# A change to a kernel

A Trainium2 kernel in raw Bass. Each change is traced through the code before it is run; then its result is given, and at the end why.

## The inputs

From the reference program:

~~~python
kernel_name = 'mk_gnn_resnorm_d4_gnn_r32_c24c62'
~~~

The reference program's inputs, by name, type and shape:

~~~text
x: float32 [50000, 128]
src: int32 [25000]
dst: int32 [25000]
edge_weight1: float32 [25000, 1]
node_vec: float32 [50000]
L0_gnn_W: float32 [128, 128]
L0_gnn_att: float32 [1, 8, 32]
L1_gnn_fc11_w: float32 [128, 128]
L1_gnn_fc11_b: float32 [128]
L1_gnn_fc12_w: float32 [128, 128]
L1_gnn_fc12_b: float32 [128]
L1_gnn_fc13_w: float32 [128, 128]
L1_gnn_fc13_b: float32 [128]
L1_gnn_conv1_w: float32 [128, 128]
L1_gnn_conv1_b: float32 [128]
L1_gnn_fc21_w: float32 [128, 128]
L1_gnn_fc21_b: float32 [128]
L1_gnn_fc22_w: float32 [128, 128]
L1_gnn_fc22_b: float32 [128]
L1_gnn_fc23_w: float32 [128, 128]
L1_gnn_fc23_b: float32 [128]
L1_gnn_conv2_w: float32 [128, 128]
L1_gnn_conv2_b: float32 [128]
L2_gnn_Wq: float32 [128, 128]
L2_gnn_Wk: float32 [128, 128]
L2_gnn_Wv: float32 [128, 128]
L2_gnn_Wo: float32 [128, 128]
L2_gnn_bo: float32 [128]
L2_gnn_Wf1: float32 [128, 512]
L2_gnn_bf1: float32 [512]
L2_gnn_Wf2: float32 [512, 128]
L2_gnn_bf2: float32 [128]
L2_gnn_g1: float32 [128]
L2_gnn_b1: float32 [128]
L2_gnn_g2: float32 [128]
L2_gnn_b2: float32 [128]
L3_gnn_Ws0: float32 [128, 128]
L3_gnn_Wn0: float32 [128, 128]
L3_gnn_b0: float32 [128]
L3_gnn_Ws1: float32 [128, 128]
L3_gnn_Wn1: float32 [128, 128]
L3_gnn_b1: float32 [128]
L3_gnn_Ws2: float32 [128, 128]
L3_gnn_Wn2: float32 [128, 128]
L3_gnn_b2: float32 [128]
~~~

## The kernel

This version passes the check below. Parts that the changes do not touch are left out, as marked.

~~~python
from contextlib import ExitStack, contextmanager
import concourse.bass as bass
from concourse import mybir
ALU = mybir.AluOpType
ACT = mybir.ActivationFunctionType
F32 = mybir.dt.float32
F16 = mybir.dt.float16
I32 = mybir.dt.int32
P = 128
D = 128
N = 50000
E = 25000
TB = 4
BLK = TB * P
NODE_BLOCKS = -(-N // BLK)
NPAD = NODE_BLOCKS * BLK
# ... lines 17 to 43 left out
def run_blocks(eng, blocks, body, unroll=2):
    first = 4
    for b in range(first):
        body(b, b % unroll, b // unroll)
    rounds = (blocks - first) // unroll
    with eng.Fori(0, rounds) as i:
        for s in range(unroll):
            body(i * unroll + (first + s), s, i + first // unroll)
    for b in range(first + rounds * unroll, blocks):
        body(b, b % unroll, b // unroll)
def back(lag, b, s, turn, unroll=4):
    return b - lag, (s - lag) % unroll, turn - 1 if s < lag else turn
def later(b, lag=2):
    return not isinstance(b, int) or b >= lag
def block_rows(table, b):
    return table[bass.ds(b * BLK, BLK), :].rearrange("(p j) c -> p j c", j=TB)
def as_row(v):
    return v.rearrange("(a c) -> a c", a=1)
def setup(nc, k, x, src, dst, edge_w, node_vec, w):
    R = len(k.vec_names)
    with phase(nc, "setup") as (sb, ps, sem):
# ... lines 65 to 139 left out
        def _(pool):
# ... lines 141 to 150 left out
            def gather_nv(b, s, turn):
                pool.wait_ge(staged, b + 1)
                pool.nop(nofuse=True)
# ... lines 154 to 156 left out
            run_blocks(pool, EDGE_BLOCKS, gather_nv)
# ... lines 158 to 181 left out
        def _(dve):
# ... lines 183 to 219 left out
            for i, (a, b) in enumerate((("fc11_b", "conv1_b"), ("fc21_b", "conv2_b"))):
                a, b = k.vec_names.index(a), k.vec_names.index(b)
                dve.tensor_tensor(k.bsum[:, i:i + 1], k.vec[:, a:a + 1], k.vec[:, b:b + 1], ALU.add).then_inc(sums, 1)
# ... lines 223 to 238 left out
            run_blocks(dve, EDGE_BLOCKS, keep)
# ... lines 240 to 243 left out
def sort_edges(nc, k, which):
    pay, key_dram, out = k.payload[which], k.key_dram[which], k.sorted_dram[which]
    with phase(nc, f"sort{which}") as (sb, ps, sem):
# ... lines 247 to 265 left out
        total = ps("total", [P, 512])
# ... lines 267 to 278 left out
        def _(sp):
# ... lines 280 to 283 left out
            run_blocks(sp, EDGE_BLOCKS, load_rows)
# ... lines 285 to 290 left out
        def _(dve):
# ... lines 292 to 303 left out
            run_blocks(dve, EDGE_BLOCKS, count)
            dve.wait_ge(counted, TILES)
            dve.tensor_copy(counts[:, :], total[:, 0:NCOL]).then_inc(step, 1)
# ... lines 307 to 309 left out
            dve.tensor_tensor_scan(col_sum[:, 1:NCOL + 1], k.ones[:, 0:NCOL], sums[:, 0, 0:NCOL], 0.0, ALU.mult, ALU.add).then_inc(step, 1)
            dve.wait_ge(step, 3)
            dve.tensor_tensor(start[:, :], sums[:, 1, 0:NCOL], col_sum[:, 0:NCOL], ALU.add).then_inc(step, 1)
            def stage(b, s):
                dve.tensor_copy(key_now[:, s, :], pay[:, bass.ds(b * TB, TB), 0]).then_inc(keys_staged, 1)
            def place_block(b, s, turn):
# ... lines 316 to 336 left out
                dve.scalar_tensor_tensor(place[:, s, :], found[:, s, :], 1.0, rank[:, s, :], ALU.add, ALU.add).then_inc(cargo_ready, 1)
                dve.tensor_copy(cargo[:, s, :, :], pay[:, bass.ds(b * TB, TB), :]).then_inc(cargo_ready, 1)
            run_blocks(dve, EDGE_BLOCKS, place_block)
        @block.tensor
        def _(pe):
            def count(b, s, turn):
                for j in range(TB):
                    pe.wait_ge(onehots, b * (2 * TB) + 2 * (j + 1))
                    pe.matmul(total[:, 0:NCOL], oh_part[:, s, j, :], oh_col[:, s, j, :],
                              start=isinstance(b, int) and b == 0 and j == 0, stop=False, skip_group_check=True).then_inc(counted, 1)
            run_blocks(pe, EDGE_BLOCKS, count)
# ... lines 348 to 351 left out
            pe.matmul(total[:, 0:NCOL], k.ident[:, :], start[:, :], start=True, stop=False, skip_group_check=True).then_inc(added, 1)
            def place_block(b, s, turn):
                for j in range(TB):
# ... lines 355 to 359 left out
                    pe.matmul(total[:, 0:NCOL], oh_part[:, s, j, :], oh_col[:, s, j, :], start=False, stop=False,
# ... lines 361 to 365 left out
            run_blocks(pe, EDGE_BLOCKS, place_block)
        @block.scalar
        def _(act):
            def keep(b, s, turn):
                for j in range(TB):
# ... lines 371 to 373 left out
                    act.copy(base[:, j % 2, :], total[:, 0:NCOL]).then_inc(base_ready, 1)
                    act.wait_ge(turned_ok, b * TB + (j + 1))
                    act.copy(oh_turned[:, j % 2, :], turned[:, j % 2, 0:P]).then_inc(turned_kept, 1)
            run_blocks(act, EDGE_BLOCKS, keep)
        @block.gpsimd
        def _(pool):
            def send(b, s, turn):
                pool.wait_ge(cargo_ready, b * 2 + 2)
                pool.nop(nofuse=True)
# ... lines 383 to 385 left out
            run_blocks(pool, EDGE_BLOCKS, send)
# ... lines 387 to 389 left out
def sorted_lists(nc, k, which):
    table = k.sorted_dram[which]
    with phase(nc, f"lists{which}") as (sb, ps, sem):
# ... lines 393 to 404 left out
        def _(sp):
            for i in range(3):
                first = (1, 0, 2)[i]
                sp.dma_start(words[:, i, :, :, :].rearrange("t h p w -> t h (p w)"),
                             table[first:first + EPAD, :].rearrange("(h t p) w -> t h (p w)", h=2, p=P)).then_inc(loaded, 16)
# ... lines 410 to 418 left out
        def _(dve):
# ... lines 420 to 431 left out
            dve.tensor_tensor(idx[:, 2], diff[:, :, :], spare[:, :, :], ALU.add).then_inc(step, 1)
# ... lines 433 to 455 left out
def scatter_add_rows(pool, target, rows, index, done):
    for j in range(TB):
        pool.indirect_dma_start(out=target, out_offset=bass.IndirectOffsetOnAxis(ap=index[:, j:j + 1], axis=0),
                                in_=rows[:, j * D:(j + 1) * D], in_offset=None, bounds_check=ROWS - 1, oob_is_err=True,
                                compute_op=ALU.add).then_inc(done, 16)
def edge_pool_program(pool, gathers, end_index, target, y, stage, sems):
    index_ready, rows_used, rows_in, y_ready, sent = sems
    END = len(gathers)
    def gather(b, s, count):
        if later(b):
            pool.wait_ge(rows_used, b - 1)
        for i, (_, index, _) in enumerate(gathers):
# ... lines 468 to 470 left out
        pool.nop(nofuse=True)
        for i, (source, _, rows) in enumerate(gathers):
            gather_rows(pool, source, rows[:, s, :], stage[:, s, i, :], rows_in[s])
    def scatter(b, s, turn, count):
# ... lines 475 to 479 left out
        pool.nop(nofuse=True)
        scatter_add_rows(pool, target, y[:, s, :], stage[:, s, END, :], sent[s])
# ... lines 482 to 489 left out
    with pool.Fori(0, pairs) as i:
# ... lines 491 to 500 left out
def attend_layer0(nc, k, x):
    target = k.table[0]
    with phase(nc, "layer0") as (sb, ps, sem):
# ... lines 504 to 517 left out
        inv_done, out_done, turned_out = sem("inv_done"), sem("out_done"), sem("turned_out")
# ... lines 519 to 521 left out
        def _(pool):
            edge_pool_program(pool, [(x, k.at_key[0], xs_rows), (x, k.at_other[0], xd_rows)], k.at_end[0], target, y, stage,
                              (index_ready, rows_used, rows_in, y_ready, sent))
        @block.sync
        def _(sp):
            def load(b, s, turn):
# ... lines 528 to 532 left out
            run_blocks(sp, EDGE_BLOCKS, load)
        @block.tensor
        def _(pe):
# ... lines 536 to 551 left out
            def turn_out(b, s):
# ... lines 553 to 557 left out
                ins.then_inc(turned_out, 1)
# ... lines 559 to 562 left out
            run_blocks(pe, EDGE_BLOCKS, both)
            turn_out(EDGE_BLOCKS - 1, (EDGE_BLOCKS - 1) % 2)
        @block.scalar
        def _(act):
            def keep_y(b, s, turn):
                act.wait_ge(turned_out, b + 1)
# ... lines 569 to 571 left out
            def body(b, s, turn):
# ... lines 573 to 581 left out
                if later(b, 1):
                    keep_y(b - 1, 1 - s, turn if s else turn - 1)
            run_blocks(act, EDGE_BLOCKS, body)
            keep_y(EDGE_BLOCKS - 1, (EDGE_BLOCKS - 1) % 2, (EDGE_BLOCKS - 1) // 2)
        @block.vector
        def _(dve):
            def body(b, s, turn):
# ... lines 589 to 605 left out
                first = isinstance(b, int) and b == 0
                dve.tensor_tensor_scan(asum[:, s, :], same[:, s, :], alpha[:, :], 0.0 if first else asum[:, 1 - s, BLK - 1:BLK],
                                       ALU.mult, ALU.add).then_inc(asum_done, 1)
                dve.wait_ge(msg_done, b + 1)
                dve.tensor_tensor_scan(osum[:, s, :], same[:, s, :], msg[:, :], 0.0 if first else osum[:, 1 - s, BLK - 1:BLK],
                                       ALU.mult, ALU.add).then_inc(osum_done, 1)
# ... lines 612 to 617 left out
                if later(b):
                    dve.wait_ge(turned_out, b - 1)
                dve.scalar_tensor_tensor(out[:, s, :], inv[:, :], 1e-16, osum[:, s, :], ALU.add, ALU.mult).then_inc(out_done, 1)
            run_blocks(dve, EDGE_BLOCKS, body)
        block.__exit__(None, None, None)
def aggregate(nc, k, title, source, target, weight, relu, mean):
    with phase(nc, title) as (sb, ps, sem):
# ... lines 625 to 628 left out
        msg, total = sb("msg", [P, 2, BLK]), sb("total", [P, 2, BLK])
# ... lines 630 to 634 left out
        msg_done, total_done, multiplied = sem("msg_done"), sem("total_done"), sem("multiplied")
        ones_set, count_done, inv_done, avg_done = sem("ones_set"), sem("count_done"), sem("inv_done"), sem("avg_done")
        sums, sums_done = (avg, avg_done) if mean else (total, total_done)
# ... lines 638 to 641 left out
        def _(pool):
            edge_pool_program(pool, [(source, k.at_other[1], rows)], k.at_end[1], target, y, stage,
                              (index_ready, rows_used, rows_in, y_ready, sent))
        @block.sync
        def _(sp):
            def load(b, s, turn):
# ... lines 648 to 653 left out
            run_blocks(sp, EDGE_BLOCKS, load)
        @block.tensor
        def _(pe):
            def body(b, s, turn):
# ... lines 658 to 668 left out
                ins.then_inc(multiplied, 1)
            run_blocks(pe, EDGE_BLOCKS, body)
        @block.scalar
        def _(act):
            def body(b, s, turn):
                act.wait_ge(multiplied, b + 1)
# ... lines 675 to 677 left out
            run_blocks(act, EDGE_BLOCKS, body)
        @block.vector
        def _(dve):
            if mean:
                dve.memset(ones[:, :], 1.0).then_inc(ones_set, 1)
                dve.wait_ge(ones_set, 1)
            def body(b, s, turn):
                first = isinstance(b, int) and b == 0
                dve.wait_ge(rows_used, b + 1)
                dve.wait_ge(lines_in[s], turn * (16 * lines) + 16 * lines)
                if later(b):
                    dve.wait_ge(total_done, b - 1)
                if mean:
                    if relu:
                        dve.tensor_scalar(msg[:, s, :], p_x[:, s, :], 0.0, None, ALU.max).then_inc(msg_done, 1)
                    else:
                        dve.tensor_copy(msg[:, s, :], p_x[:, s, :]).then_inc(msg_done, 1)
                elif relu:
                    dve.scalar_tensor_tensor(msg[:, s, :], p_x[:, s, :], 0.0, wrow[:, s, :], ALU.max, ALU.mult).then_inc(msg_done, 1)
                else:
                    dve.tensor_tensor(msg[:, s, :], p_x[:, s, :], wrow[:, s, :], ALU.mult).then_inc(msg_done, 1)
                if mean:
                    if later(b, 1):
                        dve.wait_ge(inv_done, b)
                        dve.wait_ge(count_done, b)
                    dve.tensor_tensor_scan(count[:, s, :], same[:, s, :], ones[:, :], 0.0 if first else count[:, 1 - s, BLK - 1:BLK],
                                           ALU.mult, ALU.add).then_inc(count_done, 1)
                dve.wait_ge(msg_done, b + 1)
                if later(b, 1):
                    dve.wait_ge(total_done, b)
                if later(b):
                    dve.wait_ge(multiplied, b - 1)
                dve.tensor_tensor_scan(total[:, s, :], same[:, s, :], msg[:, s, :], 0.0 if first else total[:, 1 - s, BLK - 1:BLK],
                                       ALU.mult, ALU.add).then_inc(total_done, 1)
                if mean:
                    dve.wait_ge(count_done, b + 1)
                    if later(b, 1):
                        dve.wait_ge(avg_done, b)
                    dve.reciprocal(inv[:, :], count[:, s, :]).then_inc(inv_done, 1)
                    dve.wait_ge(inv_done, b + 1)
                    dve.wait_ge(total_done, b + 1)
# ... lines 719 to 724 stand in the diff
            return sb(name, [P, 2, BLK])
        xs_rows, xd_rows, xs, xd, same, y, out = (two(n) for n in ("xs_rows", "xd_rows", "xs", "xd", "same", "y", "out"))
        vs, vd, ssum, osum = (two(n) for n in ("vs", "vd", "ssum", "osum"))
        stage = sb("stage", [P, 2, 3, TB], I32)
        def one(name):
            return sb(name, [P, BLK])
        kd, dot1, dot0, self_score, reset, best = (one(n) for n in ("kd", "dot1", "dot0", "self_score", "reset", "best"))
        neg_self, weights, keep_w, pv, gv, vsum, den, inv, norm = (one(n) for n in ("neg_self", "weights", "keep_w", "pv", "gv", "vsum", "den", "inv", "norm"))
        top = sb("top", [P, 2, BLK + 1])
        gap = sb("gap", [P, 3, BLK])
        ex = sb("ex", [P, 3, BLK])
        p_s, p_d, p_qs, p_kd, p_qd, p_vs, p_vd, p_y = (ps(n, [P, 512]) for n in ("p_s", "p_d", "p_qs", "p_kd", "p_qd", "p_vs", "p_vd", "p_y"))
        index_ready, rows_used, y_ready = sem("index_ready"), sem("rows_used"), sem("y_ready")
        rows_in, sent, lines_in = ([sem(f"{n}{s}") for s in range(2)] for n in ("rows_in", "sent", "lines_in"))
        x_ready, qk_done, v_done, kd_ready, v_ready = sem("x_ready"), sem("qk_done"), sem("v_done"), sem("kd_ready"), sem("v_ready")
        dots_done, scored, self_ready = sem("dots_done"), sem("scored"), sem("self_ready")
        den_done, inv_done, norm_done = sem("den_done"), sem("inv_done"), sem("norm_done")
        step, out_done, multiplied, gaps_done, ex_done = sem("step"), sem("out_done"), sem("multiplied"), sem("gaps_done"), sem("ex_done")
        block = nc.Block()
        block.__enter__()
        @block.gpsimd
        def _(pool):
            edge_pool_program(pool, [(source, k.at_other[1], xs_rows), (source, k.at_key[1], xd_rows)], k.at_end[1], target, y, stage,
                              (index_ready, rows_used, rows_in, y_ready, sent))
        @block.sync
        def _(sp):
            def load(b, s, turn):
                if later(b):
                    sp.wait_ge(out_done, b - 1)
                sp.dma_start(same[:, s, :], as_row(k.same_dram[1][bass.ds(b * BLK, BLK)]).to_broadcast([P, BLK])).then_inc(lines_in[s], 16)
            run_blocks(sp, EDGE_BLOCKS, load)
        @block.tensor
        def _(pe):
            def products(b, s, turn):
                pe.wait_ge(rows_in[s], turn * (32 * TB) + 32 * TB)
                if later(b, 1):
                    pe.wait_ge(gaps_done, b)
                for rows, out_ in ((xs_rows, p_s), (xd_rows, p_d)):
# ... lines 763 to 772 left out
                pe.matmul(p_vd[:, :], k.W["Wv"], xd[:, s, :], start=True, stop=True).then_inc(v_done, 1)
# ... lines 774 to 776 left out
            def project(b, s):
# ... lines 778 to 782 left out
                ins.then_inc(multiplied, 1)
# ... lines 784 to 787 left out
            run_blocks(pe, EDGE_BLOCKS, both)
            project(EDGE_BLOCKS - 1, (EDGE_BLOCKS - 1) % 2)
        @block.scalar
        def _(act):
            def keep_y(b, s, turn):
                act.wait_ge(multiplied, b + 1)
# ... lines 794 to 796 left out
            def body(b, s, turn):
                act.wait_ge(rows_used, b + 1)
                if later(b):
                    act.wait_ge(v_done, b - 1)
# ... lines 801 to 806 left out
                act.wait_ge(v_done, b + 1)
# ... lines 808 to 819 left out
                if later(b, 1):
                    keep_y(b - 1, 1 - s, turn if s else turn - 1)
            run_blocks(act, EDGE_BLOCKS, body)
            keep_y(EDGE_BLOCKS - 1, (EDGE_BLOCKS - 1) % 2, (EDGE_BLOCKS - 1) // 2)
        @block.vector
        def _(dve):
# ... lines 826 to 832 left out
            def finish(b, s):
# ... lines 834 to 838 left out
                if later(b):
                    dve.wait_ge(multiplied, b - 1)
                dve.tensor_tensor(out[:, s, :], norm[:, :], vd[:, s, :], ALU.subtract).then_inc(out_done, 1)
            def body(b, s, turn):
                first = isinstance(b, int) and b == 0
# ... lines 844 to 859 left out
                if not first:
# ... lines 861 to 864 left out
                did(dve.tensor_tensor_scan(top[:, s, 1:BLK + 1], reset[:, :], best[:, :], top[:, s, 0:1], ALU.add, ALU.max))
# ... lines 866 to 874 left out
                if not first:
# ... lines 876 to 886 left out
                did(dve.tensor_tensor_scan(ssum[:, s, :], keep_w[:, :], weights[:, :], 0.0 if first else ssum[:, 1 - s, BLK - 1:BLK],
                                           ALU.mult, ALU.add))
                settle()
                did(dve.tensor_tensor_scan(osum[:, s, :], keep_w[:, :], vsum[:, :], 0.0 if first else osum[:, 1 - s, BLK - 1:BLK],
                                           ALU.mult, ALU.add))
                dve.tensor_scalar(den[:, :], ssum[:, s, :], 1e-8, None, ALU.add).then_inc(den_done, 1)
                assert n == STEPS, n
            run_blocks(dve, EDGE_BLOCKS, body)
# ... lines 895 to 898 left out
def node_pass(nc, k, title, a_table, u, b_table=None, store=None, dense=None, residual=None, target=None):
# ... lines 900 to 902 left out
    with phase(nc, title) as (sb, ps, sem):
# ... lines 904 to 907 left out
        ut, gate, prod, ot, yo = (sb(n, [P, 2, BLK]) for n in ("ut", "gate", "prod", "ot", "yo"))
        p_t = ps("p_t", [P, 2, 512])
        p_m = [ps(f"p_m{i}", [P, 512]) for i in range(3 if gated else 1)]
        p_o = ps("p_o", [P, 2, 512])
        a_in, b_in = ([sem(f"{n}{s}") for s in range(4)] for n in ("a_in", "b_in"))
        v_done, stats_done, aggr_done, shift_done, rstd_done, u_done = (sem(n) for n in ("v_done", "stats_done", "aggr_done", "shift_done", "rstd_done", "u_done"))
        u_stored, y_stored = ([sem(f"{n}{s}") for s in range(2)] for n in ("u_stored", "y_stored"))
        turned, ut_ready, multiplied, gate_ready, prod_done, ot_done, turned_out, y_done = (
            sem(n) for n in ("turned", "ut_ready", "multiplied", "gate_ready", "prod_done", "ot_done", "turned_out", "y_done"))
        v = v if u == "norm_sum" else a
        a_used = {"norm": u_done, "norm_sum": v_done, "relu": turned}[u]
        last = NODE_BLOCKS - 1
# ... lines 920 to 924 left out
        def _(sp):
            def load(b, s, turn):
                if later(b, 4):
                    sp.wait_ge(a_used, b - 3)
                sp.dma_start(a[:, s, :].rearrange("p (j c) -> p j c", j=TB), block_rows(a_table, b)).then_inc(a_in[s], 16)
                if b_table is not None:
                    if later(b, 4):
                        sp.wait_ge(y_done if residual is not None else v_done, b - 3)
                    sp.dma_start(bb[:, s, :].rearrange("p (j c) -> p j c", j=TB), block_rows(b_table, b)).then_inc(b_in[s], 16)
            run_blocks(sp, NODE_BLOCKS, load, unroll=4)
        @block.gpsimd
        def _(pool):
            def rstd_of(b, s):
                pool.wait_ge(aggr_done, b * TB + TB)
                if later(b):
                    pool.wait_ge(u_done, b - 1)
                pool.tensor_tensor(shifted[:, s, :], mv[:, s, :, 1], k.eps[:, :], ALU.add).then_inc(shift_done, 1)
                pool.wait_ge(shift_done, b + 1)
                pool.tensor_tensor(rstd[:, s, :], shifted[:, s, :], k.neg_half[:, :], ALU.pow).then_inc(rstd_done, 1)
            def store_block(b, s, table, rows, done):
                if table.shape[0] == N and isinstance(b, int) and b == last:
                    pool.dma_start(table[b * BLK:N, :].rearrange("(p j) c -> p j c", j=TB),
                                   rows[0:full, s, :].rearrange("p (j c) -> p j c", j=TB)).then_inc(done[s], 16)
                else:
                    pool.dma_start(block_rows(table, b), rows[:, s, :].rearrange("p (j c) -> p j c", j=TB)).then_inc(done[s], 16)
            def body(b, s, turn):
                if norm:
                    rstd_of(b, s)
                if store is not None and later(b, 1):
                    pool.wait_ge(u_done, b)
                    pool.nop(nofuse=True)
                    store_block(b - 1, 1 - s, store, xn, u_stored)
                if dense is not None and later(b):
                    pool.wait_ge(y_done, b - 1)
                    pool.nop(nofuse=True)
                    store_block(b - 2, s, target, yo, y_stored)
            run_blocks(pool, last, body)
            if norm:
                rstd_of(last, last % 2)
            if store is not None:
                for b in (last - 1, last):
                    pool.wait_ge(u_done, b + 1)
                    store_block(b, b % 2, store, xn, u_stored)
                for s in range(2):
                    pool.wait_ge(u_stored[s], 16 * len(range(s, NODE_BLOCKS, 2)))
            if dense is not None:
                for b in (last - 2, last - 1, last):
                    pool.wait_ge(y_done, b + 1)
                    store_block(b, b % 2, target, yo, y_stored)
                for s in range(2):
                    pool.wait_ge(y_stored[s], 16 * len(range(s, NODE_BLOCKS, 2)))
        @block.vector
        def _(dve):
            def statistics(b, s, turn):
                h = s % 2
                dve.wait_ge(a_in[s], turn * 16 + 16)
                if u == "norm_sum":
# ... lines 982 to 984 left out
                    dve.scalar_tensor_tensor(v[:, s, :], a[:, s, :], 0.0, bb[:, s, :], ALU.max, ALU.add).then_inc(v_done, 1)
                    dve.wait_ge(v_done, b + 1)
# ... lines 987 to 993 left out
                dve.nop(nofuse=True)
                for j in range(TB):
                    dve.bn_aggr(mv[:, h, j, :], stats[:, h, j, :]).then_inc(aggr_done, 1)
            def normalise(b, s, turn):
                h = s % 2
                dve.wait_ge(rstd_done, b + 1)
                if store is not None and later(b):
                    dve.wait_ge(u_stored[h], turn * 32 + s // 2 * 16)
# ... lines 1002 to 1007 left out
            def combine(b, s, turn):
                h = s % 2
                dve.wait_ge(multiplied, b + 1)
                if later(b):
                    dve.wait_ge(turned_out, b - 1)
                if gated:
                    i = dense[1]
                    dve.wait_ge(gate_ready, b + 1)
                    if later(b):
                        dve.wait_ge(ot_done, b - 1)
                    dve.scalar_tensor_tensor(prod[:, h, :], p_m[2][:, :], k.col_of(f"fc{i}3_b"), gate[:, h, :], ALU.add, ALU.mult).then_inc(prod_done, 1)
                    dve.wait_ge(prod_done, b + 1)
                    dve.scalar_tensor_tensor(ot[:, h, :], p_m[0][:, :], k.bsum[:, i - 1:i], prod[:, h, :], ALU.add, ALU.add).then_inc(ot_done, 1)
                elif dense[3]:
                    dve.scalar_tensor_tensor(ot[:, h, :], p_m[0][:, :], dense[2], ut[:, h, :], ALU.add, ALU.add).then_inc(ot_done, 1)
                else:
                    dve.tensor_scalar(ot[:, h, :], p_m[0][:, :], dense[2], None, ALU.add).then_inc(ot_done, 1)
            def add_residual(b, s, turn):
                h = s % 2
                dve.wait_ge(turned_out, b + 1)
                dve.wait_ge(b_in[s], turn * 16 + 16)
                if later(b):
                    dve.wait_ge(y_stored[h], turn * 32 + s // 2 * 16)
                dve.tensor_tensor(yo[:, h, :], p_o[:, h, :], bb[:, s, :], ALU.add).then_inc(y_done, 1)
            def body(b, s, turn):
                if norm:
                    statistics(b, s, turn)
                    if later(b, 1):
                        normalise(*back(1, b, s, turn))
                if dense is not None and later(b, combine_lag):
                    combine(*back(combine_lag, b, s, turn))
                if residual is not None and later(b):
                    add_residual(*back(2, b, s, turn))
            run_blocks(dve, NODE_BLOCKS, body, unroll=4)
# ... lines 1042 to 1050 left out
        if dense is not None:
            @block.tensor
            def _(pe):
                def turn_in(b, s, turn):
# ... lines 1055 to 1065 left out
                def multiply(b, s):
                    pe.wait_ge(ut_ready, b + 1)
                    if later(b, 1):
                        pe.wait_ge(ot_done, b)
                    if gated:
                        for m in (1, 2, 0):
                            ins = pe.matmul(p_m[m][:, :], k.W[f"fc{dense[1]}{m + 1}"], ut[:, s, :], start=True, stop=True)
                    else:
                        ins = pe.matmul(p_m[0][:, :], dense[1], ut[:, s, :], start=True, stop=True)
                    ins.then_inc(multiplied, 1)
                def turn_out(b, s):
                    pe.wait_ge(ot_done, b + 1)
                    if later(b):
                        pe.wait_ge(y_done, b - 1)
                    for j in range(TB):
                        ins = pe.transpose(p_o[:, s, j * D:(j + 1) * D], ot[:, s, j * P:(j + 1) * P], k.ident[:, :])
                    ins.then_inc(turned_out, 1)
                def body(b, s, turn):
                    turn_in(b, s, turn)
# ... lines 1085 to 1087 left out
                run_blocks(pe, NODE_BLOCKS, body, unroll=4)
                turn_out(last, last % 2)
            @block.scalar
            def _(act):
                def body(b, s, turn):
                    act.wait_ge(turned, b + 1)
                    if later(b):
                        act.wait_ge(multiplied, b - 1)
                        act.wait_ge(ot_done, b - 1)
# ... lines 1097 to 1099 left out
                        act.activation(ut[:, s, :], p_t[:, s, :], ACT.Relu).then_inc(ut_ready, 1)
                    if residual is None and later(b, 1):
                        keep_y(b - 1, 1 - s, turn if s else turn - 1)
                    if gated:
                        act.wait_ge(multiplied, b + 1)
                        if later(b):
                            act.wait_ge(prod_done, b - 1)
                        act.activation(gate[:, s, :], p_m[1][:, :], ACT.Identity, bias=k.col_of(f"fc{dense[1]}2_b")).then_inc(gate_ready, 1)
                def keep_y(b, s, turn):
                    act.wait_ge(turned_out, b + 1)
                    if later(b):
                        act.wait_ge(y_stored[s], turn * 16)
                    act.copy(yo[:, s, :], p_o[:, s, :]).then_inc(y_done, 1)
                run_blocks(act, NODE_BLOCKS, body)
                if residual is None:
                    keep_y(last, last % 2, last // 2)
        block.__exit__(None, None, None)
def ffn_pass(nc, k, sum_table, x_table, store, weight, bias, target):
    with phase(nc, "ffn") as (sb, ps, sem):
        def two(name):
            return sb(name, [P, 2, BLK])
        a, xb = (sb(n, [P, 4, BLK]) for n in ("a", "xb"))
        xn, xt, yt, zn, zg, v, x3, ut, ot, yo = (two(n) for n in ("xn", "xt", "yt", "zn", "zg", "v", "x3", "ut", "ot", "yo"))
        hidden = sb("hidden", [P, 4, BLK])
        xplus = two("xplus")
        g2_block, b2_block = sb("g2_block", [P, BLK]), sb("b2_block", [P, BLK])
        stats = [sb(f"stats{i}", [P, 2, TB, 6]) for i in range(3)]
        mv = [sb(f"mv{i}", [P, 2, TB, 2]) for i in range(3)]
        shifted, rstd = [sb(f"shifted{i}", [P, 2, TB]) for i in range(3)], [sb(f"rstd{i}", [P, 2, TB]) for i in range(3)]
        p_t, p_h, p_f, p_z, p_u = ps("p_t", [P, 512]), ps("p_h", [P, 2, 512]), ps("p_f", [P, 512]), ps("p_z", [P, 2, 512]), ps("p_u", [P, 512])
        p_m = ps("p_m", [P, 512])
        a_in, x_in = ([sem(f"{n}{s}") for s in range(4)] for n in ("a_in", "x_in"))
        u_stored, y_stored = ([sem(f"{n}{s}") for s in range(2)] for n in ("u_stored", "y_stored"))
        stats_done, aggr_done, shift_done, rstd_done = ([sem(f"{n}{i}") for i in range(3)] for n in ("stats_done", "aggr_done", "shift_done", "rstd_done"))
        tiled, xn_done, turned, xt_ready, h_done, gelu_done, f_done, yt_done = (
            sem(n) for n in ("tiled", "xn_done", "turned", "xt_ready", "h_done", "gelu_done", "f_done", "yt_done"))
        z_turned, zn_done, zg_done, xplus_done, v_done, x3_done, u_turned, ut_ready = (
            sem(n) for n in ("z_turned", "zn_done", "zg_done", "xplus_done", "v_done", "x3_done", "u_turned", "ut_ready"))
        multiplied, ot_done, turned_out, y_done = (sem(n) for n in ("multiplied", "ot_done", "turned_out", "y_done"))
# ... lines 1139 to 1158 stand in the diff
                if later(b, 4):
                    sp.wait_ge(xn_done, b - 3)
                sp.dma_start(a[:, s, :].rearrange("p (j c) -> p j c", j=TB), block_rows(sum_table, b)).then_inc(a_in[s], 16)
# ... lines 1162 to 1168 stand in the diff
                def f(b, s, turn):
                    pool.wait_ge(aggr_done[i], b * TB + TB)
                    if later(b):
                        pool.wait_ge(used, b - 1)
                    pool.tensor_tensor(shifted[i][:, s % 2, :], mv[i][:, s % 2, :, 1], k.eps[:, :], ALU.add).then_inc(shift_done[i], 1)
# ... lines 1174 to 1192 stand in the diff
                dve.tensor_copy(g2_block[:, j * D:(j + 1) * D], k.g2[:, :]).then_inc(tiled, 1)
                dve.tensor_copy(b2_block[:, j * D:(j + 1) * D], k.b2[:, :]).then_inc(tiled, 1)
            dve.wait_ge(tiled, 2 * TB)
            def statistics(i, b, s, rows, used):
                if later(b):
                    dve.wait_ge(aggr_done[i], b * TB - TB)
                for j in range(TB):
                    dve.bn_stats(stats[i][:, s % 2, j, :], rows[:, j * D:(j + 1) * D]).then_inc(stats_done[i], 1)
                if later(b):
                    dve.wait_ge(used, b - 1)
                dve.wait_ge(stats_done[i], b * TB + TB)
                dve.nop(nofuse=True)
                for j in range(TB):
                    dve.bn_aggr(mv[i][:, s % 2, j, :], stats[i][:, s % 2, j, :]).then_inc(aggr_done[i], 1)
            def normalise(i, b, s, out_, rows, done):
                dve.wait_ge(rstd_done[i], b + 1)
                for j in range(TB):
                    ins = dve.tensor_scalar(out_[:, j * D:(j + 1) * D], rows[:, j * D:(j + 1) * D], mv[i][:, s % 2, j, 0:1], rstd[i][:, s % 2, j:j + 1],
                                            ALU.subtract, ALU.mult)
                ins.then_inc(done, 1)
            def stage_a1(b, s, turn):
                dve.wait_ge(a_in[s], turn * 16 + 16)
                statistics(0, b, s, a[:, s], xn_done)
            def stage_a2(b, s, turn):
                if later(b):
                    dve.wait_ge(turned, b - 1)
                normalise(0, b, s, xn[:, s % 2], a[:, s], xn_done)
            def stage_a3(b, s, turn):
                dve.wait_ge(f_done, b + 1)
                if later(b):
                    dve.wait_ge(z_turned, b - 1)
                dve.scalar_tensor_tensor(yt[:, s % 2, :], p_f[:, :], k.col_of("bf2"), xt[:, s % 2, :], ALU.add, ALU.add).then_inc(yt_done, 1)
# ... lines 1225 to 1234 stand in the diff
                normalise(1, b, s, zn[:, s % 2], p_z[:, s % 2], zn_done)
                dve.wait_ge(zn_done, b + 1)
                if later(b):
                    dve.wait_ge(v_done, b - 1)
                dve.tensor_tensor(zg[:, s % 2, :], zn[:, s % 2, :], g2_block[:, :], ALU.mult).then_inc(zg_done, 1)
                dve.wait_ge(zg_done, b + 1)
                dve.wait_ge(xplus_done, b + 1)
                if later(b):
                    dve.wait_ge(x3_done, b - 1)
                dve.tensor_tensor(v[:, s % 2, :], zg[:, s % 2, :], xplus[:, s % 2, :], ALU.add).then_inc(v_done, 1)
                dve.wait_ge(v_done, b + 1)
                statistics(2, b, s, v[:, s % 2], x3_done)
            def stage_b3(b, s, turn):
                if later(b):
# ... lines 1249 to 1260 stand in the diff
                pe.wait_ge(xn_done, b + 1)
                if later(b, 1):
                    pe.wait_ge(xt_ready, b)
                for j in range(TB):
                    ins = pe.transpose(p_t[:, j * P:(j + 1) * P], xn[:, s % 2, j * D:(j + 1) * D], k.ident[:, :])
                ins.then_inc(turned, 1)
            def ffn(b, s, turn):
                pe.wait_ge(xt_ready, b + 1)
                for c in range(4):
                    if c >= 2 or later(b, 1):
                        pe.wait_ge(gelu_done, b * 4 + (c - 1))
                    pe.matmul(p_h[:, c % 2, :], k.W["Wf1"][:, c * D:(c + 1) * D], xt[:, s % 2, :], start=True, stop=True).then_inc(h_done, 1)
                    if c >= 1:
                        second(b, c - 1)
                second(b, 3).then_inc(f_done, 1)
            def second(b, c):
                pe.wait_ge(gelu_done, b * 4 + (c + 1))
                if c == 0 and later(b, 1):
                    pe.wait_ge(yt_done, b)
                return pe.matmul(p_f[:, :], k.W["Wf2"][:, c, :], hidden[:, c, :], start=c == 0, stop=c == 3)
            def turn_z(b, s, turn):
                pe.wait_ge(yt_done, b + 1)
                if later(b):
                    pe.wait_ge(zn_done, b - 1)
                for j in range(TB):
                    ins = pe.transpose(p_z[:, s % 2, j * D:(j + 1) * D], yt[:, s % 2, j * P:(j + 1) * P], k.ident[:, :])
# ... lines 1287 to 1294 stand in the diff
            def last_product(b, s, turn):
                pe.wait_ge(ut_ready, b + 1)
                if later(b, 1):
                    pe.wait_ge(ot_done, b)
                pe.matmul(p_m[:, :], weight, ut[:, s % 2, :], start=True, stop=True).then_inc(multiplied, 1)
            def turn_y(b, s, turn):
                pe.wait_ge(ot_done, b + 1)
# ... lines 1302 to 1308 stand in the diff
                act.wait_ge(turned, b + 1)
                if later(b):
                    act.wait_ge(yt_done, b - 1)
                act.activation(xt[:, s % 2, :], p_t[:, :], ACT.Identity, scale=k.col_of("g1"), bias=k.col_of("b1")).then_inc(xt_ready, 1)
            def gelus(b, s, turn):
                for c in range(4):
                    act.wait_ge(h_done, b * 4 + (c + 1))
                    if later(b, 1):
                        act.wait_ge(f_done, b)
                    act.activation(hidden[:, c, :], p_h[:, c % 2, :], ACT.Gelu, bias=k.col_of(f"bf1_{c}")).then_inc(gelu_done, 1)
            def take_u(b, s, turn):
                act.wait_ge(u_turned, b + 1)
                if later(b):
                    act.wait_ge(multiplied, b - 1)
                act.copy(ut[:, s % 2, :], p_u[:, :]).then_inc(ut_ready, 1)
            def keep_y(b, s, turn):
                act.wait_ge(turned_out, b + 1)
# ... lines 1326 to 1332 stand in the diff
def build(nc, a, out):
    k = Kit()
    w = {
        "fc11": a["L1_gnn_fc11_w"], "fc12": a["L1_gnn_fc12_w"], "fc13": a["L1_gnn_fc13_w"], "conv1": a["L1_gnn_conv1_w"],
        "fc21": a["L1_gnn_fc21_w"], "fc22": a["L1_gnn_fc22_w"], "fc23": a["L1_gnn_fc23_w"], "conv2": a["L1_gnn_conv2_w"],
        "Wq": a["L2_gnn_Wq"], "Wk": a["L2_gnn_Wk"], "Wv": a["L2_gnn_Wv"], "Wo": a["L2_gnn_Wo"], "Wf1": a["L2_gnn_Wf1"],
        "Wf2": a["L2_gnn_Wf2"], "W0": a["L0_gnn_W"],
        "Ws0": a["L3_gnn_Ws0"], "Wn0": a["L3_gnn_Wn0"], "Ws1": a["L3_gnn_Ws1"], "Wn1": a["L3_gnn_Wn1"],
        "Ws2": a["L3_gnn_Ws2"], "Wn2": a["L3_gnn_Wn2"], "g2": a["L2_gnn_g2"], "b2": a["L2_gnn_b2"],
        "fc11_b": a["L1_gnn_fc11_b"], "conv1_b": a["L1_gnn_conv1_b"], "fc12_b": a["L1_gnn_fc12_b"], "fc13_b": a["L1_gnn_fc13_b"],
        "fc21_b": a["L1_gnn_fc21_b"], "conv2_b": a["L1_gnn_conv2_b"], "fc22_b": a["L1_gnn_fc22_b"], "fc23_b": a["L1_gnn_fc23_b"],
        "bo": a["L2_gnn_bo"], "bf2": a["L2_gnn_bf2"], "g1": a["L2_gnn_g1"], "b1": a["L2_gnn_b1"],
        "b0_3": a["L3_gnn_b0"], "b1_3": a["L3_gnn_b1"], "b2_3": a["L3_gnn_b2"],
        "attL": a["L0_gnn_att"][:, :, 0:HID], "attR": a["L0_gnn_att"][:, :, HID:2 * HID],
    }
    for c in range(4):
        w[f"bf1_{c}"] = a["L2_gnn_bf1"][c * D:(c + 1) * D]
    k.vec_names = VECTORS
    def dram(name, shape, dt=F32):
        return nc.dram_tensor(name, shape, dt).ap()
    k.key_dram = [dram(f"keys{i}", (EPAD,), I32) for i in range(2)]
    k.oth_dram = [dram(f"others{i}", (EPAD,), I32) for i in range(2)]
    k.w_dram = dram("edge_weights", (EPAD,))
    k.sorted_dram = [dram(f"sorted{i}", (EPAD + 2, 4)) for i in range(2)]
    k.same_dram = [dram(f"same{i}", (EPAD,)) for i in range(2)]
    k.weight_dram = [dram(f"weight{i}", (EPAD,)) for i in range(2)]
    k.nv_dram = [dram(f"nv{i}", (EPAD,)) for i in range(2)]
    k.table = [dram(f"table{i}", (ROWS, D)) for i in range(2)]
    k.x1, k.x2, k.x3 = (dram(n, (NPAD, D)) for n in ("x1", "x2", "x3"))
    with ExitStack() as ctx:
        def sb(name, shape, dt=F32):
            return ctx.enter_context(nc.sbuf_tensor(name, shape, dt))
        k.W = {}
        squares = ["fc11", "fc12", "fc13", "conv1", "fc21", "fc22", "fc23", "conv2", "Wq", "Wk", "Wv", "Wo", "W0T", "Ws0T", "Wn0T",
                   "Ws1T", "Wn1T", "Ws2T", "Wn2T", "WvT", "attLW", "attRW", "Wvo"]
        all_w = sb("all_w", [P, len(squares), D])
        for i, name in enumerate(squares):
            k.W[name] = all_w[:, i, :]
        k.W["Wf1"] = sb("Wf1", [P, 4 * D])[:, :]
# ... lines 1372 to 1376 left out
        k.before, k.above, k.head = sb("before", [P, P]), sb("above", [P, P]), sb("head_mask", [P, P])
# ... lines 1378 to 1390 left out
        first, second = k.table
        col = k.col_of
        attend_layer0(nc, k, a["x"])
        node_pass(nc, k, "own1", first, "norm", store=k.x1, dense=("gated", 1), target=second)
        aggregate(nc, k, "conv1", k.x1, second, k.W["conv1"], relu=False, mean=False)
        node_pass(nc, k, "own2", second, "relu", dense=("gated", 2), target=first)
        aggregate(nc, k, "conv2", second, first, k.W["conv2"], relu=True, mean=False)
        node_pass(nc, k, "value", first, "norm_sum", b_table=k.x1, store=k.x2, dense=("linear", k.W["Wvo"], col("bo"), True), target=second)
        attend_layer2(nc, k, k.x2, second)
        ffn_pass(nc, k, second, k.x2, k.x3, k.W["Ws0T"], col("b0_3"), first)
        aggregate(nc, k, "sage0", k.x3, first, k.W["Wn0T"], relu=False, mean=True)
        node_pass(nc, k, "own4", first, "relu", dense=("linear", k.W["Ws1T"], col("b1_3"), True), target=second)
        aggregate(nc, k, "sage1", first, second, k.W["Wn1T"], relu=True, mean=True)
        node_pass(nc, k, "own5", second, "relu", dense=("linear", k.W["Ws2T"], col("b2_3"), False), residual=k.x3, target=first)
        aggregate(nc, k, "sage2", second, first, k.W["Wn2T"], relu=True, mean=True)
        node_pass(nc, k, "last", first, "norm", store=out)
# ... lines 1407 to 1425 left out
~~~

## The check

Each version is built for the chip and then run in the instruction-level simulator with its race detector on. The run must end, and the outputs must be finite and agree with the reference within bounds. A version can fail by a data race, a semaphore race, a deadlock, NaN or inf, wrong values, a read of memory that it has not written, or a refusal by the build. The simulator fills memory that was never written with NaN and refuses most reads of bytes that still belong to an earlier tile. The race detector takes semaphore waits and drains, with what follows from them, as order. Queue order serves between TensorE's matmuls and transposes, except in the row-tile case below; on another engine it does not order a compute instruction's write after an earlier compute instruction's read, whatever the distance. It also counts as data races, when nothing orders them, two engines on one PSUM bank and 32-partition quadrant, reads included; two matmuls from different row tiles of one tiling mode into one bank and quadrant; and two Pool instructions in which different Q7 cores both read or both write the same 16 partitions, the cores being counted from each operand's start partition. A wait on an engine's compute instruction covers its earlier compute instructions. Most reads of SBUF or PSUM bytes last written under another tensor's name are refused, padding included.

## Change 1, to the kernel above

~~~diff
--- before.py
+++ after.py
@@ -719,6 +719,20 @@
                     dve.tensor_tensor(avg[:, s, :], total[:, s, :], inv[:, :], ALU.mult).then_inc(avg_done, 1)
             run_blocks(dve, EDGE_BLOCKS, body)
         block.__exit__(None, None, None)
+def steps(eng, stages, total=NODE_BLOCKS):
+    first, drain = 8, max(lag for lag, _ in stages)
+    def one(n, s, turn):
+        for lag, f in stages:
+            if not isinstance(n, int) or 0 <= n - lag < total:
+                f(*back(lag, n, s, turn))
+    for n in range(first):
+        one(n, n % 4, n // 4)
+    rounds = (total - first) // 4
+    with eng.Fori(0, rounds) as i:
+        for s in range(4):
+            one(i * 4 + (first + s), s, i + first // 4)
+    for n in range(first + 4 * rounds, total + drain):
+        one(n, n % 4, n // 4)
 def attend_layer2(nc, k, source, target):
     with phase(nc, "layer2") as (sb, ps, sem):
         def two(name):
@@ -1139,20 +1153,6 @@
         last = NODE_BLOCKS - 1
         block = nc.Block()
         block.__enter__()
-        def steps(eng, stages, total=NODE_BLOCKS):
-            def one(b, s, turn):
-                for lag, f in stages:
-                    if not isinstance(b, int) or 0 <= b - lag < total:
-                        f(*back(lag, b, s, turn))
-            first = 4
-            for b in range(first):
-                one(b, b % 4, b // 4)
-            rounds = (total - first) // 4
-            with eng.Fori(0, rounds) as i:
-                for s in range(4):
-                    one(i * 4 + (first + s), s, i + first // 4)
-            for b in range(first + 4 * rounds, total + 2):
-                one(b, b % 4, b // 4)
         @block.sync
         def _(sp):
             def load(b, s, turn):
@@ -1162,7 +1162,17 @@
                 if later(b, 4):
                     sp.wait_ge(xplus_done, b - 3)
                 sp.dma_start(xb[:, s, :].rearrange("p (j c) -> p j c", j=TB), block_rows(x_table, b)).then_inc(x_in[s], 16)
-            run_blocks(sp, NODE_BLOCKS, load, unroll=4)
+            def store_x3(b, s, turn):
+                sp.wait_ge(x3_done, b + 1)
+                sp.dma_start(block_rows(store, b), x3[:, s % 2, :].rearrange("p (j c) -> p j c", j=TB)).then_inc(u_stored[s % 2], 16)
+            def store_y(b, s, turn):
+                sp.wait_ge(y_done, b + 1)
+                sp.dma_start(block_rows(target, b), yo[:, s % 2, :].rearrange("p (j c) -> p j c", j=TB)).then_inc(y_stored[s % 2], 16)
+            steps(sp, [(0, load), (5, store_x3), (7, store_y)])
+            for s in range(2):
+                n = 16 * len(range(s, NODE_BLOCKS, 2))
+                sp.wait_ge(u_stored[s], n)
+                sp.wait_ge(y_stored[s], n)
         @block.gpsimd
         def _(pool):
             def rstd_of(i, used):
@@ -1174,19 +1184,13 @@
                     pool.wait_ge(shift_done[i], b + 1)
                     pool.tensor_tensor(rstd[i][:, s % 2, :], shifted[i][:, s % 2, :], k.neg_half[:, :], ALU.pow).then_inc(rstd_done[i], 1)
                 return f
-            def stores(b, s, turn):
-                pool.wait_ge(x3_done, b + 1)
-                pool.nop(nofuse=True)
-                pool.dma_start(block_rows(store, b), x3[:, s % 2, :].rearrange("p (j c) -> p j c", j=TB)).then_inc(u_stored[s % 2], 16)
-            def store_y(b, s, turn):
-                pool.wait_ge(y_done, b + 1)
-                pool.nop(nofuse=True)
-                pool.dma_start(block_rows(target, b), yo[:, s % 2, :].rearrange("p (j c) -> p j c", j=TB)).then_inc(y_stored[s % 2], 16)
-            steps(pool, [(0, rstd_of(0, xn_done)), (1, rstd_of(1, zn_done)), (1, rstd_of(2, x3_done)), (1, stores), (2, store_y)])
-            for s in range(2):
-                n = 16 * len(range(s, NODE_BLOCKS, 2))
-                pool.wait_ge(u_stored[s], n)
-                pool.wait_ge(y_stored[s], n)
+            def x_plus_b2(b, s, turn):
+                pool.wait_ge(x_in[s], turn * 16 + 16)
+                if later(b):
+                    pool.wait_ge(v_done, b - 1)
+                pool.tensor_tensor(xplus[:, s % 2, :], xb[:, s, :], b2_block[:, :], ALU.add).then_inc(xplus_done, 1)
+            pool.wait_ge(tiled, 2 * TB)
+            steps(pool, [(1, x_plus_b2), (0, rstd_of(0, xn_done)), (2, rstd_of(1, zn_done)), (2, rstd_of(2, x3_done))])
         @block.vector
         def _(dve):
             for j in range(TB):
@@ -1225,10 +1229,6 @@
             def stage_b1(b, s, turn):
                 dve.wait_ge(z_turned, b + 1)
                 statistics(1, b, s, p_z[:, s % 2], zn_done)
-                dve.wait_ge(x_in[s], turn * 16 + 16)
-                if later(b):
-                    dve.wait_ge(v_done, b - 1)
-                dve.tensor_tensor(xplus[:, s % 2, :], xb[:, s, :], b2_block[:, :], ALU.add).then_inc(xplus_done, 1)
             def stage_b2(b, s, turn):
                 if later(b):
                     dve.wait_ge(zg_done, b - 1)
@@ -1249,12 +1249,7 @@
                     dve.wait_ge(u_stored[s % 2], turn * 32 + s // 2 * 16)
                     dve.wait_ge(u_turned, b - 1)
                 normalise(2, b, s, x3[:, s % 2], v[:, s % 2], x3_done)
-            def stage_c(b, s, turn):
-                dve.wait_ge(multiplied, b + 1)
-                if later(b):
-                    dve.wait_ge(turned_out, b - 1)
-                dve.tensor_scalar(ot[:, s % 2, :], p_m[:, :], bias, None, ALU.add).then_inc(ot_done, 1)
-            steps(dve, [(0, stage_a1), (1, stage_b1), (0, stage_a2), (1, stage_b2), (2, stage_c), (0, stage_a3), (1, stage_b3)])
+            steps(dve, [(2, stage_b1), (0, stage_a1), (2, stage_b2), (0, stage_a2), (2, stage_b3), (1, stage_a3)])
         @block.tensor
         def _(pe):
             def turn_in(b, s, turn):
@@ -1287,8 +1282,8 @@
                 ins.then_inc(z_turned, 1)
             def turn_u(b, s, turn):
                 pe.wait_ge(x3_done, b + 1)
-                if later(b, 1):
-                    pe.wait_ge(y_done, b)
+                if later(b):
+                    pe.wait_ge(y_done, b - 1)
                 for j in range(TB):
                     ins = pe.transpose(p_u[:, j * P:(j + 1) * P], x3[:, s % 2, j * D:(j + 1) * D], k.ident[:, :])
                 ins.then_inc(u_turned, 1)
@@ -1302,7 +1297,7 @@
                 for j in range(TB):
                     ins = pe.transpose(p_u[:, j * D:(j + 1) * D], ot[:, s % 2, j * P:(j + 1) * P], k.ident[:, :])
                 ins.then_inc(turned_out, 1)
-            steps(pe, [(1, turn_z), (0, turn_in), (2, turn_u), (2, last_product), (0, ffn), (2, turn_y)])
+            steps(pe, [(1, ffn), (0, turn_in), (3, turn_u), (1, turn_z), (3, last_product), (4, turn_y)])
         @block.scalar
         def _(act):
             def take_x(b, s, turn):
@@ -1326,7 +1321,12 @@
                 if later(b):
                     act.wait_ge(y_stored[s % 2], turn * 32 + s // 2 * 16)
                 act.copy(yo[:, s % 2, :], p_u[:, :]).then_inc(y_done, 1)
-            steps(act, [(0, take_x), (2, take_u), (0, gelus), (2, keep_y)])
+            def add_bias(b, s, turn):
+                act.wait_ge(multiplied, b + 1)
+                if later(b):
+                    act.wait_ge(turned_out, b - 1)
+                act.activation(ot[:, s % 2, :], p_m[:, :], ACT.Identity, bias=bias).then_inc(ot_done, 1)
+            steps(act, [(1, gelus), (0, take_x), (3, take_u), (3, add_bias), (4, keep_y)])
         block.__exit__(None, None, None)
 VECTORS = ["fc11_b", "conv1_b", "fc12_b", "fc13_b", "fc21_b", "conv2_b", "fc22_b", "fc23_b", "bo", "bf2", "g1", "b1",
            "b0_3", "b1_3", "b2_3", "bf1_0", "bf1_1", "bf1_2", "bf1_3", "attL", "attR"]
~~~

### Trace

1. Hunks, in order.
 - `steps` moves to module level: `first` is 8 and `drain` is the largest lag.
 - The local `steps` in `ffn_pass` goes.
 - SP gains `store_x3` (lag 5), `store_y` (lag 7) and the final waits on `u_stored`, `y_stored`.
 - Pool loses the stores and gains `x_plus_b2` (xb, b2_block, xplus, `xplus_done`); its lags become 1, 0, 2, 2.
 - DVE loses the xplus add and `stage_c`; its lags are 2, 0, 2, 0, 2, 1.
 - `turn_u` now waits `y_done` for b-1 instead of b (bank p_u).
 - PE lags become ffn 1, turn_in 0, turn_u 3, turn_z 1, last_product 3, turn_y 4.
 - ACT gains `add_bias` (p_m to ot, `ot_done`), with lags 1, 0, 3, 3, 4.

2. Loop bounds. NODE_BLOCKS = ceil(50000/512) = 98. The static head is n = 0..7, rounds = 90 // 4 = 22, so the loop covers n = 8..95 and the tail is n = 96..97+drain. The symbolic part has no range test. The smallest b there is 8-7 = 1 and the largest is 95, so both are inside the table. `later` answers True for symbolic b. The smallest b under a `later` guard in the loop is 8-4 = 4 (turn_y has no guard, keep_y has one), so no wait goes negative. PE and ACT end at n = 101, SP at 104, DVE and Pool at 99.

3. Does `back` give the right turn for lags above 4? For lag 5, s = 0, n = 8 it returns turn 1, while block 3 has turn 0. `store_x3` and `store_y` use only b and `s % 2`, and (0-5) % 4 = 3 is the right slot. For lags up to 4 the formula is right: at lag 4, `s < 4` always holds, giving turn-1 and the same s. Harmless.

4. Pool's new add. The operands xb, b2_block and xplus are all SBUF and start at partition 0, so cores do not cross. b2_block is written by DVE copies that raise `tiled`, and `pool.wait_ge(tiled, 2 * TB)` covers all eight. xb[s] arrives under `x_in[s]` at turn*16+16. xplus slot reuse is held by `v_done` b-1, meaning v(b-2) has read it. The load overwriting xb[s] waits `xplus_done` b-3. The add is ordered on every side.

5. SP stores. `store_x3(b)` waits `x3_done` b+1 and `store_y(b)` waits `y_done` b+1. Buffer reuse: `stage_b3` waits `u_stored[s % 2]` at turn*32 + s//2*16; for b = 6 (turn 1, s 2) this is 48, the stores 0, 2, 4. Each parity has one store in flight, so the partial-increment problem that the Trainium skill's DMA page describes does not arise. The final counts are 16*49 each.

6. Can it lock up? At step n, DVE's b1(n-2) needs turn_z(n-2) from PE step n-1, which needs a3(n-2) from DVE step n-1. Pool runs rstd0(n) after x_plus(n-1), which needs v(n-3) from DVE step n-1. DVE's b2(n-2) needs rstd1(n-2), which Pool reaches after rstd0(n); a1(n) stands before b2 on DVE, so that is fed. b3(n-2) needs store_x3(n-4) at SP step n+1; load(n+1) there needs `xn_done` n-2 and `xplus_done` n-2, both earlier. a3(n-1) needs ffn(n-1) at PE step n and gelus(n-1) at ACT step n; ACT step n-1 ends in keep_y(n-5), which needs store_y(n-7) at SP step n. No cycle appears in these waits.

7. `add_bias`: it reads p_m after `multiplied` b+1; last_product(b) waits `ot_done` b before rewriting p_m. The ot slot is held by `turned_out` b-1, turn_y(b-2). The bias is `col("b0_3")`, a per-partition operand, the same kind as `bf1_c` uses. It is legal on ScalarE, PSUM to SBUF.

8. p_u, shared by turn_u, take_u, turn_y and keep_y, is the delicate bank. PE step n runs turn_u(n-3), last_product(n-3), turn_y(n-4). ACT step n runs take_u(n-3), add_bias(n-3), keep_y(n-4).
 First trips: n = 3 writes turn_u(0); last_product(0) waits `ut_ready` 1, so take_u(0) is finished. n = 4: turn_u(1) has no `y_done` wait and none is needed, since no turn_y has run. Then last_product(1) waits `ut_ready` 2, and turn_y(0) follows.
 Middle, n = 50: turn_u(47) waits `y_done` 46, so keep_y(45), the reader of turn_y(45) from n = 49, is done. last_product(47) waits `ut_ready` 48, so turn_y(46) may overwrite. The weaker wait is therefore enough inside the loop.

9. Does the tail keep this order? The protection of turn_y(b) against keep_y(b-1) comes from turn_u(b+1) in the same step, through its `y_done` wait. Printed in full, turn_y itself has `pe.wait_ge(ot_done, b + 1)` and then the transposes.
 n = 100: turn_u(97) waits `y_done` 96 (keep_y 0..95), last_product(97), turn_y(96) writes p_u.
 n = 101: ffn(100), turn_in(101), turn_u(98), turn_z(100), last_product(98) all fail `n - lag < total`. Only turn_y(97) runs, waiting `ot_done` 98, that is add_bias(97).
 ACT step 100 is take_u(97), add_bias(97), keep_y(96): add_bias(97) is issued before keep_y(96). So `ot_done` 98 says nothing of keep_y(96), the read of p_u `act.copy(yo[:, s % 2, :], p_u[:, :])`.

10. Does another wait order keep_y(96) before turn_y(97)? PE's last other wait is turn_u(97) at `y_done` 96, which covers keep_y(95) only. keep_y(96) itself waits `turned_out` 97, raised by turn_y(96), so it starts after that. PE meanwhile is free as soon as add_bias(97) ends. turn_y(97) therefore writes all of p_u with nothing between it and ACT's read of the same bank and all four quadrants. The PSUM page of the Trainium skill counts a TensorE write beside a ScalarE read of one bank and quadrant as a collision.

11. Other tails: turn_z, ffn and last_product carry their own waits on their bank's reader, so skipping neighbours removes nothing there. SP's n = 98..104 only drains stores.

12. Weighing. The only fault found is the unordered pair turn_y(97) and keep_y(96) on p_u in the drain of PE's steps. It is missing on every schedule, since no chain of waits joins them, and block 96 of the output could also be damaged, but the race is met first. The forecast is a failure by a data race on that PSUM bank.

Verdict before the run: it fails with a data race (chance of passing: 5 in 100).

### Result

The version failed with a data race.

~~~text
PsumBankConflict: PSUM bank conflict (core 0): Activation READ(ffn_p_u) and the earlier PE WRITE(ffn_p_u) both use PSUM bank 6, partitions 0-31, and nothing orders them: the earlier instruction is PE instruction #9546 and engine Activation is only synchronized with PE instructions through #9542.
Prior Instruction I-10663 :  PE Matmult out=[dt.float32@ffn_p_u_set+384:[[512, 128], [1, 128]]] in=[dt.float32@ident_set:[[128, 128], [1, 128]], dt.float32@ffn_ot_set+896:[[1024, 128], [1, 128]]] start_tensor_calc=True stop_tensor_calc=True is_transpose=True tile_size=(128, 128) tile_position=(0, 0)  update:S[ffn_turned_out]++1
Current Instruction I-11059 : ACT TensorCopy wait:S[ffn_y_stored0]>=768 out=[dt.float32@ffn_yo_set:[[1024, 128], [1, 512]]] in=[dt.float32@ffn_p_u_set:[[512, 128], [1, 512]]]  update:S[ffn_y_done]++1
~~~

## Trying a fix

Steps 9 and 10 found it: ACT's read with `S[ffn_y_stored0]>=768` is keep_y(96), and PE #9546, reading `ffn_ot_set+896`, is turn_y(97)'s last transpose. ACT is synchronized through #9542, the end of turn_y(96). turn_y needs its own wait on keep_y(b-1).

~~~diff
--- before.py
+++ after.py
@@ -1295,4 +1295,6 @@
             def turn_y(b, s, turn):
                 pe.wait_ge(ot_done, b + 1)
+                if later(b, 1):
+                    pe.wait_ge(y_done, b)
                 for j in range(TB):
                     ins = pe.transpose(p_u[:, j * D:(j + 1) * D], ot[:, s % 2, j * P:(j + 1) * P], k.ident[:, :])
~~~

turn_y(97) now waits `y_done` 97, so keep_y(96) has read p_u before the transposes start. In the loop, turn_y(n-4) waits for keep_y(n-5) of ACT step n-1, which needs only turn_y(n-5) and store_y(n-7), so no cycle is added; block 0 skips the wait. Inside the loop turn_u already waits for the same count. The remaining risk is a fault in the last drain steps or a later phase that this one hid. Chance of passing: 93 in 100.

The patched version passed the check.

The run confirms that `turn_y` lacked this wait; the patched version was not run on a chip. The patch cures the fault and keeps the change. In the loop `turn_u` already imposes the order; only the drain loses an overlap, `turn_y(97)` beside `keep_y(96)`. "needs only turn_y(n-5) and store_y(n-7)" is too narrow: ACT's earlier work counts too, for example `add_bias(n-4)`, which waits for `last_product(n-4)`, from PE step n-1.

## Why change 1 failed

The deciding rule, from the message and the Trainium skill's PSUM page alike, is that two engines on one bank and quadrant need an order. In the passing kernel `turn_u` and `turn_y` shared lag 2, and `pe.wait_ge(y_done, b)` in `turn_u` came first. A run on a chip could go wrong too: by that page the collision raises an error and the reader mostly gets wrong data. No chip run shows it.

The trace in hindsight. The forecast of the trace was right; steps 9 and 10 decided it. One sentence of step 10 is inexact: `turn_u(97)` holds PE's last other wait on `y_done`, not its last other wait, since `last_product(97)` (`ut_ready` 98, `ot_done` 97) and `turn_y(96)` (`ot_done` 97) wait after it. None of these covers `keep_y(96)`, so the conclusion stands. The trace named no second fault, and none showed.

To carry over. When software-pipeline stages that share a buffer or a PSUM bank get different lags, run the drain trips by hand: a stage protected only by a neighbouring stage's wait loses it once that neighbour is cut off by the range test.
